# A change to a kernel

A Trainium2 kernel in raw Bass. Each change is traced through the code before it is run; then its result is given, and at the end why.

## The inputs

From the reference program:

~~~python
kernel_name = 'mk_xattn_ffn_d1_seqx_r4_e6dd6f'
~~~

The reference program's inputs, by name, type and shape:

~~~text
x: float32 [32, 128, 512]
ctx_2048: float32 [32, 128, 512]
mask_Bx1xSxS_fk0: float32 [32, 1, 128, 128]
L0_xattn_Wq: float32 [512, 512]
L0_xattn_Wk: float32 [512, 512]
L0_xattn_Wv: float32 [512, 512]
L0_xattn_Wo: float32 [512, 512]
L0_xattn_gate: float32 [1, 32, 1, 1]
L0_ffn_router_w: float32 [8, 512]
L0_ffn_w1: float32 [8, 704, 512]
L0_ffn_w2: float32 [8, 512, 352]
~~~

## The kernel

This version passes the check below. Parts that the changes do not touch are left out, as marked.

~~~python
from contextlib import ExitStack
import numpy as np
import concourse.bass as bass
from concourse import mybir
F32, F32R, F16 = mybir.dt.float32, mybir.dt.float32r, mybir.dt.float16
BF16, I32, U32 = mybir.dt.bfloat16, mybir.dt.int32, mybir.dt.uint32
ALU, ACT, AX = mybir.AluOpType, mybir.ActivationFunctionType, mybir.AxisListType
P = 128
NB = 32
T = NB * P
D = 512
NC_ = D // P
NH = 32
HD = D // NH
NE = 8
F = 352
FCH = [(0, 128), (128, 128), (256, 96)]
WS = 64.0
YS = 16.0
EPS = 1e-5
# ... lines 21 to 26 stand in the diff
TERMS = ((0, 0), (0, 1), (1, 0))
class Batch:
    def __init__(self, it, off, unroll=2):
        self.it, self.off, self.unroll = it, off, unroll
        self.n = unroll * it + off
        self.par = off % 2
    def shift(self, d):
        return Batch(self.it, self.off + d, self.unroll)
    def use(self, buffers):
        return self.unroll // buffers * self.it + self.off // buffers
class Event:
    def __init__(self, sem, per=1):
        self.sem, self.per = sem, per
    def at(self, batch, k=None):
        value = self.per * batch.n + (self.per if k is None else k)
        return max(value, 0) if isinstance(value, int) else value
# ... lines 43 to 47 left out
    def at(self, batch):
        value = 16 * batch.use(len(self.sems)) + 16
        return max(value, 0) if isinstance(value, int) else value
def attention_phase(nc, ctx, dram, keep):
    def sb(name, shape, dt):
        return ctx.enter_context(nc.sbuf_tensor(name, shape, dt))
    def ps(name, shape, dt):
        return ctx.enter_context(nc.psum_tensor(name, shape, dt))
    def ev(name, per=1):
        return Event(keep["semaphores"].enter_context(nc.semaphore(name)), per)
    def ld(name, n):
        return Loaded([keep["semaphores"].enter_context(nc.semaphore(f"{name}{k}")) for k in range(n)])
    w1s, count, ident16, held = keep["w1s"], keep["count"], keep["ident16"], keep["held"]
    entry, tab = keep["entry"], keep["tab"]
    wst = keep["wst"]
    iot, slot, tiles, ends, ex, begin, valid, at, exi, ati = keep["slots"]
    wts = keep["qkv"] + [sb("w_o", [P, NC_, 2, D], F16)]
    wq, wk, wv, wo = wts
    identr = sb("identr", [P, P], F32R)
# ... lines 67 to 73 stand in the diff
    xin = sb("xin", [P, 2, D], F32)
    xres = sb("xres", [P, 2, D], F32)
    cin = sb("cin", [P, D], F32)
    msk = sb("msk", [P, 2, P], F32)
    mskp = sb("mskp", [P, 2, 2, P], F32R)
    stat = sb("stat", [P, 2, 8], F32)
    mv = sb("mv", [P, 2, 4], F32)
    mhalf = sb("mhalf", [P, 1], F32)
    scale = sb("scale", [P, 1], F32)
    xcs = sb("xcs", [P, 2, D], F16)
    xT = sb("xT", [P, 2, NC_, P], F16)
    cT = sb("cT", [P, 2, NC_, P], F16)
    t1 = sb("t1", [P, D], F32)
    t2 = sb("t2", [P, D], F32)
    qs = sb("qs", [P, NH, 4, HD], F16)
    ks = sb("ks", [P, NH, 4, HD], F16)
    aks = sb("aks", [P, NH, 4, HD], F16)
    qz = sb("qz", [P, PAIRS, 2, P], F16)
    kk = sb("kk", [P, 2, PAIRS, P], F16)
    kst, akst = kk[:, 0], kk[:, 1]
    vv = sb("vv", [P, 2, 2, NH, VW], F32)
    mx = sb("mx", [P, 2, NH], F32)
    mr = sb("mr", [P, 2, NH], F32)
# ... lines 97 to 103 stand in the diff
    x2 = sb("x2", [P, D], F32)
    ohs = sb("ohs", [P, 2, D], F16)
    hT = sb("hT", [P, 2, NC_, P], F16)
    rwf = sb("rwf", [P, NC_, NE], F32)
    rw = sb("rw", [P, NC_, 2, NE], F16)
    lg = sb("lg", [P, NE], F32)
    top = sb("top", [P, 8], F32)
    key = sb("key", [P, 2, NE], F32)
    lowest = sb("lowest", [P, 2], F32)
    gap = sb("gap", [P, 4], F32)
    w2nd = sb("w2nd", [P, 1], F32)
    iota8 = sb("iota8", [P, NE], F32)
    ebase = sb("ebase", [P, NE], F32)
    oh = sb("oh", [P, 2, NE], F32)
    sel = sb("sel", [P, NE], BF16)
    unsel = sb("unsel", [P, NE], F32)
    wsel = sb("wsel", [P, NE], F32)
    tok = sb("tok", [P, 2], F32)
    pos = sb("pos", [P, NE], F32)
# ... lines 123 to 129 stand in the diff
    def half(bank):
        return bank[:, :].bitcast(F16).rearrange("p (a n) -> p a n", a=8)
    x_in, c_in, m_in, w_in = ld("x_in", 2), ld("c_in", 1), ld("m_in", 2), ld("w_in", 1)
    out_st, h2_st = ld("out_st", 1), ld("h2_st", 1)
    list_st, list_held = ev("list_st", 16 * NE), ev("list_held")
    const_in, wt_in = ld("const_in", 1), [ld(f"wt_in{k}", 1) for k in range(4)]
    pool_c, dve_c, act_c = ev("pool_c"), ev("dve_c"), ev("act_c")
    iot_d = ev("iot_d")
    wt_hi, wt_lo = ev("wt_hi"), ev("wt_lo")
    x_part = ev("x_part", 2)
    x_ve, x_rs, x_kept, x_n = (ev(n) for n in ("x_ve", "x_rs", "x_kept", "x_n"))
    x_hi, x_lo, x_tp, x_T = ev("x_hi"), ev("x_lo"), ev("x_tp"), ev("x_T")
    c_hi, c_lo, c_tp, c_T = ev("c_hi"), ev("c_lo"), ev("c_tp"), ev("c_T")
    ak_p, av_p, q_p, k_p, v_p = (ev(n) for n in ("ak_p", "av_p", "q_p", "k_p", "v_p"))
    ak_hi, ak_lo, av_v, v_v = ev("ak_hi"), ev("ak_lo"), ev("av_v"), ev("v_v")
    q_t1, q_t2, q_r, q_hi, q_lo = (ev(n) for n in ("q_t1", "q_t2", "q_r", "q_hi", "q_lo"))
    k_t1, k_t2, k_r, k_hi, k_lo = (ev(n) for n in ("k_t1", "k_t2", "k_r", "k_hi", "k_lo"))
    m_hi, m_lo = ev("m_hi"), ev("m_lo")
    w_sc, w_hi, w_lo = ev("w_sc"), ev("w_hi"), ev("w_lo")
    stk_t, stk_o = ev("stk_t", GROUPS), ev("stk_o", GROUPS)
# ... lines 150 to 155 stand in the diff
    h_ve, h_rs, h_n, h_hi, h_lo = (ev(n) for n in ("h_ve", "h_rs", "h_n", "h_hi", "h_lo"))
    h_tp, h_T, r_p, r_lg = (ev(n) for n in ("h_tp", "h_T", "r_p", "r_lg"))
    r_pick = ev("r_pick", 10)
    r_gap, r_ex, r_weigh = ev("r_gap"), ev("r_ex"), ev("r_weigh", 4)
    r_sel, r_un, r_row = (ev(n) for n in ("r_sel", "r_un", "r_row"))
    f_p, f_c, f_pos, f_cnt, f_step = ev("f_p"), ev("f_c"), ev("f_pos"), ev("f_cnt"), ev("f_step", 4)
    block = ctx.enter_context(nc.Block())
    A0 = Batch(0, 0)
    def walk(eng, step, first, last):
        def near(b, lacks):
            step(b, *(None if d in lacks else b.shift(d) for d in (-2, -1, 1, 2)))
# ... lines 167 to 177 left out
    def heads(t):
        return t[:, :].rearrange("p (h d) -> p h d", d=HD)
    def twice(t):
        return heads(t).unsqueeze(2).to_broadcast([P, NH, 2, HD])
    def slice_of(n, part):
        return w1s[:, bass.ds(n.n, 1), part, :].rearrange("p a n -> p (a n)")
    def m_bank():
        return md[0][:, :].bitcast(BF16)[:, 0:2 * P].rearrange(
            "p (a n) -> p a n", a=2)
    @block.sync
    def _(sp):
        def load_x(n):
# ... lines 190 to 192 left out
            sp.dma_start(xin[:, n.par, :], source).then_inc(x_in.sem(n), 16)
# ... lines 194 to 197 left out
        def load_m(n):
# ... lines 199 to 201 left out
            sp.dma_start(msk[:, n.par, :], source).then_inc(m_in.sem(n), 16)
# ... lines 203 to 213 left out
        for k, n in enumerate((0, 1, 2, 3)):
            stage = keep["stage"](n)
            sp.dma_start(stage, dram["w"][n]).then_inc(wt_in[n].sems[0], 16)
            if k == 0:
# ... lines 218 to 221 left out
                sp.dma_start(tg[:, :], dram["gate"].to_broadcast([P, NH])).then_inc(const_in.sems[0], 16)
# ... lines 223 to 246 left out
    def _(pool):
        marks = [0]
        def const(ins):
            ins.then_inc(pool_c.sem, 1)
            marks[0] += 1
            pool.wait_ge(pool_c.sem, marks[0])
        const(pool.memset(mhalf[:, :], -0.5))
        const(pool.memset(held[:, 2:4], 1.0))
        const(pool.memset(scale[:, :], WS))
        const(pool.memset(identf[:, :], 1.0))
        const(pool.affine_select(out=identf[:, :], in_=identf[:, :], compare_op=ALU.is_equal, fill=0.0,
                                 base=0, pattern=[[-1, P]], channel_multiplier=1))
# ... lines 259 to 265 stand in the diff
            const(pool.affine_select(out=hsel[:, :], in_=hsel[:, :], compare_op=ALU.not_equal, fill=1.0,
                                     base=-NH * part, pattern=[[-1, NH]], channel_multiplier=1))
        const(pool.iota(posi[:, 0:NE], pattern=[[1, NE]], base=0, channel_multiplier=0))
        const(pool.tensor_copy(iota8[:, :], posi[:, 0:NE]))
        const(pool.iota(posi[:, 0:1], pattern=[[1, 1]], base=0, channel_multiplier=1))
        const(pool.tensor_copy(tok[:, 0:1], posi[:, 0:1]))
        const(pool.tensor_scalar(tok[:, 1:2], tok[:, 0:1], -1.0, float(T - 1), ALU.mult, ALU.add))
        const(pool.tensor_scalar(ebase[:, :], iota8[:, :], float(T), None, ALU.mult))
        const(pool.memset(count[:, :], 0.0))
        def stage_a(n):
            pool.wait_ge(x_ve.sem, x_ve.at(n))
            pool.tensor_tensor(mv[:, 0, 3:4], mv[:, 0, 2:3], mhalf[:, :], ALU.pow).then_inc(x_rs.sem, 1)
        def x_low(n):
            pool.wait_ge(x_hi.sem, x_hi.at(n))
            pool.tensor_tensor(xcs[:, 1, :], nat[:, :], xcs[:, 0, :], ALU.subtract).then_inc(x_lo.sem, 1)
        def keep_x(n):
            pool.wait_ge(x_in.sem(n), x_in.at(n))
            pool.wait_ge(x_2.sem, x_2.at(n.shift(-2)))
            one = held[:, 2:3].to_broadcast([P, D])
            pool.tensor_tensor(xres[:, n.par, :], xin[:, n.par, :], one, ALU.mult).then_inc(x_kept.sem, 1)
        def rotate(n, e1, e2, er, eh, el, high, rest):
            pool.wait_ge(e1.sem, e1.at(n))
            pool.wait_ge(e2.sem, e2.at(n))
            pool.tensor_tensor(t1[:, :], t1[:, :], t2[:, :], ALU.add).then_inc(er.sem, 1)
# ... lines 290 to 304 left out
                stage_a(m)
                x_low(m)
            if c:
                enter_lists(c)
        def w_slice(n):
            pool.wait_ge(w_in.sem(n), w_in.at(n))
            by = scale[:, :].to_broadcast([P, 2 * F])
            pool.tensor_tensor(wst[:, :], wst[:, :], by, ALU.mult).then_inc(w_sc.sem, 1)
            pool.wait_ge(w_hi.sem, w_hi.at(n))
            pool.wait_ge(w_sc.sem, w_sc.at(n))
            pool.tensor_tensor(slice_of(n, 1), wst[:, :], slice_of(n, 0),
# ... lines 316 to 322 stand in the diff
            pool.tensor_tensor(mv[:, 1, 3:4], mv[:, 1, 2:3], mhalf[:, :], ALU.pow).then_inc(h_rs.sem, 1)
        def enter_lists(n):
            pool.wait_ge(f_pos.sem, f_pos.at(n))
            pool.wait_ge(r_row.sem, r_row.at(n))
            pool.wait_ge(list_held.sem, list_held.at(n.shift(-1)))
            pool.tensor_tensor(held[:, 1:2], held[:, 2:3], held[:, 2:3], ALU.add).then_inc(list_held.sem, 1)
            for e in range(NE):
                pool.indirect_dma_start(
                    out=dram["lists"], out_offset=bass.IndirectOffsetOnAxis(ap=posi[:, e:e + 1], axis=0),
                    in_=row[:, e, :], in_offset=None).then_inc(list_st.sem, 16)
        def first(n):
# ... lines 334 to 349 left out
    def _(act):
        def x_high(n):
            act.wait_ge(x_n.sem, x_n.at(n))
            act.wait_ge(c_tp.sem, c_tp.at(n.shift(-1)))
            act.activation(xcs[:, 0, :], nat[:, :], ACT.Copy).then_inc(x_hi.sem, 1)
        def ctx_hi(n):
            act.wait_ge(c_in.sem(n), c_in.at(n))
            act.wait_ge(x_tp.sem, x_tp.at(n))
            act.activation(xcs[:, 0, :], cin[:, :], ACT.Copy).then_inc(c_hi.sem, 1)
        act.wait_ge(const_in.sem(A0), const_in.at(A0.shift(2)))
        act.activation(tg[:, :], tg[:, :], ACT.Tanh).then_inc(act_c.sem, 1)
        for k, n in enumerate((0, 1, 2, 3)):
            act.wait_ge(wt_in[n].sem(A0), wt_in[n].at(A0))
            act.activation(wts[n][:, :, 0, :], keep["stage"](n), ACT.Copy, scale=WS).then_inc(wt_hi.sem, 1)
# ... lines 364 to 366 left out
        act.activation(rw[:, :, 0, :], rwf[:, :, :], ACT.Copy, scale=WS).then_inc(act_c.sem, 1)
        def x_turned(n):
            act.wait_ge(x_tp.sem, x_tp.at(n))
            act.wait_ge(v_p.sem, v_p.at(n.shift(-1)))
            act.activation(xT[:, :, :, :].rearrange("p a c n -> p (a c) n"), half(ma[0]),
                           ACT.Copy).then_inc(x_T.sem, 1)
        def ctx_turned(n):
            act.wait_ge(c_tp.sem, c_tp.at(n))
            act.wait_ge(av_p.sem, av_p.at(n.shift(-1)))
            act.activation(cT[:, :, :, :].rearrange("p a c n -> p (a c) n"), half(ma[0]),
                           ACT.Copy).then_inc(c_T.sem, 1)
        def ak_high(n):
            act.wait_ge(ak_p.sem, ak_p.at(n))
            act.wait_ge(stk_t.sem, stk_t.at(n.shift(-1)))
            act.activation(aks[:, :, 0:4:2, :], twice(ma[1]), ACT.Copy, scale=1 / WS).then_inc(ak_hi.sem, 1)
        def adapter_values(n):
            act.wait_ge(av_p.sem, av_p.at(n))
            act.wait_ge(av_pe.sem, av_pe.at(n.shift(-2)))
            act.activation(vv[:, n.par, 1, :, 0:HD], heads(ma[1]), ACT.Copy, scale=1 / WS).then_inc(av_v.sem, 1)
        def mask_hi(n):
            act.wait_ge(m_in.sem(n), m_in.at(n))
            act.wait_ge(t_pe.sem, t_pe.at(n.shift(-2)))
            act.activation(mskp[:, n.par, 0, :], msk[:, n.par, :], ACT.Copy).then_inc(m_hi.sem, 1)
        def q_high(n):
            act.wait_ge(q_r.sem, q_r.at(n))
            act.wait_ge(stk_t.sem, stk_t.at(n.shift(-1)))
            act.activation(qs[:, :, 0:2, :], twice(t1), ACT.Copy).then_inc(q_hi.sem, 1)
        def k_high(n):
            act.wait_ge(k_r.sem, k_r.at(n))
            act.wait_ge(stk_t.sem, stk_t.at(n.shift(-1)))
            act.activation(ks[:, :, 0:4:2, :], twice(t1), ACT.Copy).then_inc(k_hi.sem, 1)
        def own_values(n):
            act.wait_ge(v_p.sem, v_p.at(n))
            act.wait_ge(av_pe.sem, av_pe.at(n.shift(-2)))
            act.activation(vv[:, n.par, 0, :, 0:HD], heads(ma[0]), ACT.Copy, scale=1 / WS).then_inc(v_v.sem, 1)
        def stack_out(n, g):
            act.wait_ge(t_pe.sem, t_pe.at(n.shift(-1), 2 * g + 2))
            act.wait_ge(stk_t.sem, stk_t.at(n, g + 1))
            bank, pairs = half(ma[g % 2]), slice(2 * g, 2 * g + 2)
            for j in range(2):
                r = slice(64 * j, 64 * j + 64)
                act.activation(qz[r, pairs, j, :], bank[r, 0:2], ACT.Copy)
            keys = bank[:, 2:6].rearrange("p (k a) n -> p k a n", k=2)
            act.activation(kk[:, :, pairs, :], keys, ACT.Copy).then_inc(stk_o.sem, 1)
        def exps(n, u):
            path = u % 2
# ... lines 413 to 418 stand in the diff
        def out_hi(n):
            act.wait_ge(n_o.sem, n_o.at(n))
            act.wait_ge(h_tp.sem, h_tp.at(n.shift(-1)))
            act.wait_ge(h2_st.sem(n.shift(-1)), h2_st.at(n.shift(-1)))
            act.activation(ohs[:, 0, :], nat[:, :], ACT.Copy).then_inc(o_hi.sem, 1)
        def out_T(n):
            act.wait_ge(o_tp.sem, o_tp.at(n))
            act.wait_ge(o_p.sem, o_p.at(n.shift(-1)))
            act.activation(oT[:, :, :, :].rearrange("p a c n -> p (a c) n"), half(md[0]),
                           ACT.Copy).then_inc(o_T.sem, 1)
        def h_high(n):
            act.wait_ge(h_n.sem, h_n.at(n))
            act.wait_ge(o_tp.sem, o_tp.at(n))
            act.activation(ohs[:, 0, :], nat[:, :], ACT.Copy).then_inc(h_hi.sem, 1)
        def h_transposed(n):
            act.wait_ge(h_tp.sem, h_tp.at(n))
            act.wait_ge(r_p.sem, r_p.at(n.shift(-1)))
            act.activation(hT[:, :, :, :].rearrange("p a c n -> p (a c) n"), half(md[0]), ACT.Copy).then_inc(h_T.sem, 1)
        def router_exp(n):
            act.wait_ge(r_gap.sem, r_gap.at(n))
            act.activation(gap[:, 1:2], gap[:, 0:1], ACT.Exp, scale=1 / WS).then_inc(r_ex.sem, 1)
# ... lines 440 to 445 stand in the diff
                        mask_hi(n)
                    w_slice(b)
                if u == 1 and d:
                    out_hi(d)
                if u == 2 and n:
                    q_high(n)
                if u == 2 and c:
                    router_exp(c)
                if u == 3 and n:
                    ctx_turned(n)
                if u == 3 and d:
                    out_T(d)
                if u == 4 and n:
                    k_high(n)
                if u == 5 and d:
                    h_high(d)
                if u == 6 and n:
                    ak_high(n)
                if u == 7 and d:
                    h_transposed(d)
                if u == 11 and m:
# ... lines 467 to 472 stand in the diff
            if m:
                x_turned(m)
        def first(n):
            mask_hi(n)
            x_turned(n)
            ctx_hi(n)
            q_high(n)
            ctx_turned(n)
            k_high(n)
            ak_high(n)
            x_high(n.shift(1))
# ... lines 484 to 497 left out
    def _(dve):
# ... lines 499 to 501 left out
        def mask_lo(n):
            dve.wait_ge(m_hi.sem, m_hi.at(n))
            dve.tensor_tensor(mskp[:, n.par, 1, :], msk[:, n.par, :], mskp[:, n.par, 0, :].bitcast(F32),
                              ALU.subtract).then_inc(m_lo.sem, 1)
        def x_low(n):
            dve.wait_ge(x_hi.sem, x_hi.at(n))
            dve.tensor_tensor(xcs[:, 1, :], nat[:, :], xcs[:, 0, :], ALU.subtract).then_inc(x_lo.sem, 1)
        def stats_x(n):
            dve.wait_ge(x_in.sem(n), x_in.at(n))
            dve.bn_stats(stat[:, 0, 0:6], xin[:, n.par, :]).then_inc(x_part.sem, 1)
            dve.wait_ge(x_part.sem, x_part.at(n, 1))
            dve.memset(held[:, 0:1], 0.0)
            dve.bn_aggr(mv[:, 0, 0:2], stat[:, 0, 0:6]).then_inc(x_part.sem, 1)
            dve.wait_ge(x_part.sem, x_part.at(n, 2))
            dve.tensor_scalar(mv[:, 0, 2:3], mv[:, 0, 1:2], EPS, None, ALU.add).then_inc(x_ve.sem, 1)
        def norm_x(n):
            dve.wait_ge(x_rs.sem, x_rs.at(n))
            dve.wait_ge(h_hi.sem, h_hi.at(n.shift(-3)))
            dve.wait_ge(h_lo.sem, h_lo.at(n.shift(-3)))
            dve.tensor_scalar(nat[:, :], xin[:, n.par, :], mv[:, 0, 0:1], mv[:, 0, 3:4], ALU.subtract,
# ... lines 522 to 527 stand in the diff
        for k, n in enumerate((0, 1, 2, 3)):
            if k == 0:
                stats_x(A0)
                norm_x(A0)
            if k == 1:
                x_low(A0)
                mask_lo(A0)
            dve.wait_ge(wt_hi.sem, k + 1)
            dve.scalar_tensor_tensor(out=wts[n][:, :, 1, :], in0=keep["stage"](n), scalar=WS,
                                     in1=wts[n][:, :, 0, :], op0=ALU.mult, op1=ALU.subtract).then_inc(wt_lo.sem, 1)
        dve.wait_ge(act_c.sem, 2)
        dve.scalar_tensor_tensor(out=rw[:, :, 1, :], in0=rwf[:, :, :], scalar=WS, in1=rw[:, :, 0, :],
                                 op0=ALU.mult, op1=ALU.subtract).then_inc(dve_c.sem, 1)
        dve.wait_ge(const_in.sem(A0), const_in.at(A0.shift(2)))
        def ak_low(n):
            dve.wait_ge(ak_hi.sem, ak_hi.at(n))
            for j in range(2):
                i = dve.scalar_tensor_tensor(out=aks[:, :, 2 * j + 1, :], in0=heads(ma[1]), scalar=1 / WS,
                                             in1=aks[:, :, 0, :], op0=ALU.mult, op1=ALU.subtract)
            i.then_inc(ak_lo.sem, 1)
        def rotate(n, tab, bank, proj, e1, e2, free):
            dve.wait_ge(proj.sem, proj.at(n))
            free()
            cos = rope[:, tab, :].unsqueeze(1).to_broadcast([P, NH, HD])
            dve.tensor_tensor(heads(t1), heads(bank), cos, ALU.mult).then_inc(e1.sem, 1)
            for j in range(2):
                a, z = slice(8 * j, 8 * j + 8), slice(8 - 8 * j, 16 - 8 * j)
                sin = rope[:, tab + 1, a].unsqueeze(1).to_broadcast([P, NH, HD // 2])
                i = dve.tensor_tensor(heads(t2)[:, :, a], heads(bank)[:, :, z], sin, ALU.mult)
# ... lines 557 to 562 left out
        def rotate_k(n):
            def free():
                dve.wait_ge(q_lo.sem, q_lo.at(n))
                dve.wait_ge(q_hi.sem, q_hi.at(n))
            rotate(n, 2, ma[1], k_p, k_t1, k_t2, free)
        def maxima(n, g):
            dve.wait_ge(s_pe.sem, s_pe.at(n, g + 1))
            dve.wait_ge(s_own.sem, s_own.at(n, g))
            dve.tensor_reduce(mx[:, 1, 4 * g:4 * g + 4], sm[1][:, :, :], AX.X, ALU.max).then_inc(s_ad.sem, 1)
            for j in range(4):
                h = 4 * g + j
# ... lines 574 to 580 stand in the diff
            p3 = [mp[:, :, k, :] for k in range(3)]
            dve.tensor_scalar(p3[0], mx[:, :, :], -1.0, None, ALU.mult).then_inc(m_part.sem, 1)
            dve.wait_ge(m_part.sem, m_part.at(n, 1))
            dve.scalar_tensor_tensor(out=mr[:, :, :], in0=mx[:, :, :], scalar=-1.0, in1=p3[0],
                                     op0=ALU.mult, op1=ALU.subtract).then_inc(m_part.sem, 1)
            dve.wait_ge(m_part.sem, m_part.at(n, 2))
            dve.tensor_copy(p3[1], mr[:, :, :]).then_inc(m_part.sem, 1)
            dve.wait_ge(m_part.sem, m_part.at(n, 3))
# ... lines 589 to 608 stand in the diff
                dve.wait_ge(x_hi.sem, x_hi.at(x_batch))
                dve.wait_ge(x_lo.sem, x_lo.at(x_batch))
            dve.wait_ge(n_o1.sem, n_o1.at(n))
# ... lines 612 to 618 stand in the diff
        def residual(n):
            dve.wait_ge(o_p.sem, o_p.at(n))
            dve.wait_ge(x_kept.sem, x_kept.at(n))
            dve.wait_ge(out_st.sem(n.shift(-1)), out_st.at(n.shift(-1)))
            dve.scalar_tensor_tensor(out=x2[:, :], in0=md[1][:, :], scalar=1 / WS, in1=xres[:, n.par, :],
                                     op0=ALU.mult, op1=ALU.add).then_inc(x_2.sem, 1)
            dve.wait_ge(x_2.sem, x_2.at(n))
            dve.bn_stats(stat[:, 1, 0:6], x2[:, :]).then_inc(h_part.sem, 1)
            dve.wait_ge(h_part.sem, h_part.at(n, 1))
            dve.memset(held[:, 0:1], 0.0)
            dve.bn_aggr(mv[:, 1, 0:2], stat[:, 1, 0:6]).then_inc(h_part.sem, 1)
            dve.wait_ge(h_part.sem, h_part.at(n, 2))
            dve.tensor_scalar(mv[:, 1, 2:3], mv[:, 1, 1:2], EPS, None, ALU.add).then_inc(h_ve.sem, 1)
        def norm_h(n):
# ... lines 633 to 635 left out
            dve.tensor_scalar(nat[:, :], x2[:, :], mv[:, 1, 0:1], mv[:, 1, 3:4], ALU.subtract,
                              ALU.mult).then_inc(h_n.sem, 1)
        def h_low(n):
            dve.wait_ge(h_hi.sem, h_hi.at(n))
            dve.tensor_tensor(ohs[:, 1, :], nat[:, :], ohs[:, 0, :], ALU.subtract).then_inc(h_lo.sem, 1)
        def router_logits(n):
            dve.wait_ge(r_p.sem, r_p.at(n))
            dve.tensor_copy(lg[:, :], md[1][:, 0:NE]).then_inc(r_lg.sem, 1)
        def router_top(n):
# ... lines 645 to 649 left out
            for k in range(2):
# ... lines 651 to 653 left out
                dve.tensor_tensor(key[:, k, :], key[:, k, :], iota8[:, :], ALU.add).then_inc(r_pick.sem, 1)
                dve.wait_ge(r_pick.sem, r_pick.at(n, 3 + 4 * k))
                if k:
                    dve.scalar_tensor_tensor(out=key[:, k, :], in0=oh[:, 0, :], scalar=2.0 * NE,
                                             in1=key[:, k, :], op0=ALU.mult, op1=ALU.add).then_inc(r_pick.sem, 1)
# ... lines 659 to 661 left out
                dve.tensor_scalar(oh[:, k, :], iota8[:, :], -float(NE), lowest[:, k:k + 1], ALU.add,
                                  ALU.is_equal).then_inc(r_pick.sem, 1)
                dve.wait_ge(r_pick.sem, r_pick.at(n, 5 + 5 * k))
            dve.wait_ge(f_p.sem, f_p.at(n.shift(-1)))
            dve.tensor_tensor(sel[:, :], oh[:, 0, :], oh[:, 1, :], ALU.add).then_inc(r_sel.sem, 1)
        def router_counts(n):
            dve.wait_ge(f_p.sem, f_p.at(n))
            dve.tensor_tensor(pos[:, :], md[1][:, 0:NE], count[:, :], ALU.add).then_inc(f_c.sem, 1)
            dve.wait_ge(f_c.sem, f_c.at(n))
            dve.tensor_tensor(count[:, :], md[1][:, NE:2 * NE], count[:, :], ALU.add).then_inc(f_cnt.sem, 1)
        def router_weights(n):
            dve.wait_ge(r_ex.sem, r_ex.at(n))
            dve.tensor_scalar(gap[:, 2:3], gap[:, 1:2], 1.0, None, ALU.add).then_inc(r_weigh.sem, 1)
            dve.wait_ge(r_weigh.sem, r_weigh.at(n, 1))
            dve.reciprocal(gap[:, 3:4], gap[:, 2:3]).then_inc(r_weigh.sem, 1)
# ... lines 677 to 682 left out
            dve.tensor_copy(row[:, :, :].bitcast(I32)[:, :, 0], tok[:, 0:1].to_broadcast([P, NE]))
            dve.scalar_tensor_tensor(out=row[:, :, 1], in0=oh[:, 1, :], scalar=w2nd[:, :], in1=wsel[:, :],
                                     op0=ALU.mult, op1=ALU.add).then_inc(r_row.sem, 1)
            dve.tensor_scalar(unsel[:, :], sel[:, :], -1.0, 1.0, ALU.mult, ALU.add).then_inc(r_un.sem, 1)
            dve.wait_ge(r_un.sem, r_un.at(n))
            dve.scalar_tensor_tensor(out=pos[:, :], in0=unsel[:, :], scalar=tok[:, 1:2], in1=pos[:, :],
                                     op0=ALU.mult, op1=ALU.add).then_inc(f_step.sem, 1)
            dve.wait_ge(f_step.sem, f_step.at(n, 1))
            dve.tensor_tensor(pos[:, :], pos[:, :], ebase[:, :], ALU.add).then_inc(f_step.sem, 1)
            dve.wait_ge(f_step.sem, f_step.at(n, 2))
            dve.tensor_copy(posi[:, :], pos[:, :]).then_inc(f_pos.sem, 1)
            dve.tensor_tensor(key[:, :, :], oh[:, :, :], pos[:, :].unsqueeze(1).to_broadcast([P, 2, NE]),
                              ALU.mult).then_inc(f_step.sem, 1)
            dve.wait_ge(f_step.sem, f_step.at(n, 3))
            dve.tensor_reduce(entry[:, bass.ds(n.n, 1), :].rearrange("p a k -> p (a k)"), key[:, :, :], AX.X,
                              ALU.add)
            dve.tensor_scalar(tok[:, 0:1], tok[:, 0:1], float(P), None, ALU.add)
            dve.tensor_scalar(tok[:, 1:2], tok[:, 1:2], float(-P), None, ALU.add).then_inc(f_step.sem, 1)
            dve.wait_ge(f_step.sem, f_step.at(n, 4))
        def step(b, c, d, n, m):
# ... lines 703 to 712 left out
            if c:
                router_top(c)
                router_counts(c)
            if n:
                rotate_k(n)
            if c:
                router_weights(c)
            values_out(b, 0)
            if d:
                residual(d)
                norm_h(d)
# ... lines 724 to 749 stand in the diff
            rotate_k(n)
            ak_low(n)
            stats_x(n.shift(1))
            norm_x(n.shift(1))
            for g in range(GROUPS):
                maxima(n, g)
            neg_max(n)
        def last(n):
            norm_out(n)
            sum_out(n, None)
            router_top(n.shift(-1))
# ... lines 761 to 771 left out
        def experts_slots():
# ... lines 773 to 784 left out
            table(dve.tensor_copy(steps[:, 1:NE, :], steps[:, 0:1, :].to_broadcast([P, NE - 1, T // P])))
            table(dve.tensor_tensor(steps[:, :, :], count[:, :].unsqueeze(2).to_broadcast([P, NE, T // P]),
                                    steps[:, :, :], ALU.is_gt))
            table(dve.tensor_reduce(tiles[:, :], steps[:, :, :], AX.X, ALU.add))
            table(dve.tensor_tensor_scan(ends[:, :], tiles[:, :], tiles[:, :], 0.0, ALU.add, ALU.bypass))
            table(dve.tensor_tensor(past[:, :, :], ends[:, :].unsqueeze(1).to_broadcast([P, SLOTS, NE]),
                                    slot[:, :].unsqueeze(2).to_broadcast([P, SLOTS, NE]), ALU.is_le))
            table(dve.tensor_tensor(past2[:, :, :], past[:, :, :],
                                    tiles[:, :].unsqueeze(1).to_broadcast([P, SLOTS, NE]), ALU.mult))
            table(dve.tensor_reduce(ex[:, :], past[:, :, :], AX.X, ALU.add))
            table(dve.tensor_reduce(begin[:, :], past2[:, :, :], AX.X, ALU.add))
# ... lines 796 to 798 left out
            table(dve.scalar_tensor_tensor(out=at[:, :], in0=ex[:, :], scalar=float(T // P), in1=at[:, :],
                                           op0=ALU.mult, op1=ALU.add))
# ... lines 801 to 805 left out
    def _(pe):
# ... lines 807 to 861 left out
        def scores(n, g):
# ... lines 863 to 865 left out
            for path, keys, used in ((1, akst, s_ad), (0, kst, s_own)):
                pe.wait_ge(used.sem, used.at(n, g))
                for j in range(4):
                    h = 4 * g + j
                    i = pe.matmul(sm[path][:, j, :], qz[:, h // 2, h % 2, :], keys[:, h // 2, :],
                                  start=True, stop=True)
            i.then_inc(s_pe.sem, 1)
        def max_turn(n):
            pe.wait_ge(mp3.sem, mp3.at(n))
            for path in range(2):
                i = pe.transpose(m_bank()[0:3 * NH, path, :], mp[:, path, :, :].rearrange("p a h -> p (a h)"),
                                 ident_bf[:, :])
            i.then_inc(mp_t.sem, 1)
        def scores_T(n, u):
            g, path = u // 2, u % 2
# ... lines 881 to 886 left out
            bank, keys = st[path], (kst, akst)[path]
# ... lines 888 to 891 left out
            if path == 0:
                for part in range(2):
                    pe.matmul(bank[:, :, :], mskp[:, n.par, part, :],
                              identr[:, :].unsqueeze(1).to_broadcast([P, 4, P]), start=False, stop=False,
                              skip_group_check=True)
            for j in range(4):
                h = 4 * g + j
                i = pe.matmul(bank[:, j, :], hsel[:, h:h + 1].to_broadcast([3 * NH, P]), mT[:, path, :],
                              start=False, stop=(j == 3), skip_group_check=True)
            i.then_inc(t_pe.sem, 1)
        def values(n, u):
            g, path = u // 2, u % 2
            pe.wait_ge(p_ex.sem, p_ex.at(n, u + 1))
            if u == 0:
# ... lines 906 to 917 stand in the diff
            transposes(md[0], ohs).then_inc(o_tp.sem, 1)
        def out_project(n):
            pe.wait_ge(o_T.sem, o_T.at(n))
            pe.wait_ge(f_cnt.sem, f_cnt.at(n.shift(-1)))
            pe.wait_ge(f_c.sem, f_c.at(n.shift(-1)))
            project(md[1], oT, wo).then_inc(o_p.sem, 1)
        def h_turn(n):
            pe.wait_ge(h_lo.sem, h_lo.at(n))
            pe.wait_ge(h_hi.sem, h_hi.at(n))
            transposes(md[0], ohs).then_inc(h_tp.sem, 1)
        def router(n):
            pe.wait_ge(h_T.sem, h_T.at(n))
            project(md[1], hT, rw, NE).then_inc(r_p.sem, 1)
# ... lines 931 to 937 stand in the diff
                if u == 1 and n:
                    q(n)
                if u == 2 and n:
                    k(n)
                    ctx_turn(n)
                if u == 2 and d:
                    out_turn(d)
                if u == 3 and c:
                    places(c)
                if u == 4 and d:
                    out_project(d)
                if u == 5 and n:
                    ak(n)
                if u == 7 and d:
# ... lines 952 to 957 stand in the diff
                    scores(n, u - 9)
                if u:
                    values(b, u - 1)
            values(b, 2 * GROUPS - 1)
            if n:
# ... lines 963 to 968 stand in the diff
                max_turn(n)
        def first(n):
            pe.wait_ge(dve_c.sem, 1)
            x_turn(n)
            wait_weight(1)
            q(n)
            wait_weight(2)
            k(n)
            ctx_turn(n)
            ak(n)
            stack(n, 0)
# ... lines 980 to 997 left out
def expert_phase(nc, ctx, dram, keep):
    def sb(name, shape, dt):
        return ctx.enter_context(nc.sbuf_tensor(name, shape, dt))
    def ps(name, shape, dt):
        return ctx.enter_context(nc.psum_tensor(name, shape, dt))
    def sem(name):
        return keep["semaphores"].enter_context(nc.semaphore(name))
    def ev(name, per=1):
        return Event(sem(name), per)
    w1s, count, ident16, held = keep["w1s"], keep["count"], keep["ident16"], keep["held"]
    entry, tab = keep["entry"], keep["tab"]
    iot, slot, tiles, ends, ex, begin, valid, at, exi, ati = keep["slots"]
# ... lines 1010 to 1029 left out
    y1 = [[ps(f"y1_{k}{j}", [P, 512], F32) for j in range(2)] for k in range(2)]
    px = ps("px", [P, 8, P], F16)
    py = ps("py", [P, 8, P], F16)
    y2 = [ps(f"y2_{k}", [P, 512], F32) for k in range(2)]
    w2_in = keep["w2_in"]
    w2_hi, w2_lo = ev("w2_hi"), ev("w2_lo")
# ... lines 1036 to 1038 left out
    gather_held = ev("gather_held")
    kept_in = ev("kept_in", 16)
    x2_in, o_st = (Loaded([sem(f"{n}{k}") for k in range(LB)]) for n in ("x2_in", "o_st"))
    res_in = [Event(sem(f"res_in{k}"), 32) for k in range(LB)]
    i_cp, res_held, sum_1, sum_2 = ev("i_cp"), ev("res_held"), ev("sum_1"), ev("sum_2")
    w_row, g_tp, g_T, gate_p, up_p, g_silu, y_a, y_hi, y_lo, y_tp, y_T, y_p, y_o = (
        ev(n) for n in ("w_row", "g_tp", "g_T", "gate_p", "up_p", "g_silu", "y_a", "y_hi", "y_lo", "y_tp",
# ... lines 1046 to 1120 left out
    def _(pool):
        def step(s, is_first, is_last):
# ... lines 1123 to 1125 left out
            pool.tensor_tensor(held[:, 0:1], held[:, 2:3], held[:, 2:3], ALU.add).then_inc(gather_held.sem, 1)
            pool.indirect_dma_start(
                out=hg[:, s.par, :, :].rearrange("p a n -> p (a n)"), out_offset=None, in_=dram["h2_rows"],
# ... lines 1129 to 1133 left out
        def results(n):
# ... lines 1135 to 1137 left out
            pool.tensor_tensor(held[:, 1:2], held[:, 2:3], held[:, 2:3], ALU.add).then_inc(res_held.sem, 1)
# ... lines 1139 to 1145 left out
    def _(act):
        def rows_turned(s):
            act.wait_ge(g_tp.sem, g_tp.at(s))
            act.wait_ge(up_p.sem, up_p.at(s.shift(-2)))
            act.activation(hgT[:, s.par, :, :, :].rearrange("p a c n -> p (a c) n"), px[:, :, :],
                           ACT.Copy).then_inc(g_T.sem, 1)
        for e in range(NE):
            act.wait_ge(w2_in[e % LB], 32 * (e // LB) + 32)
            act.activation(w2s[:, e, 0:2, 0, :], w2f[e % LB][:, 0:2, :], ACT.Copy, scale=WS).then_inc(w2_hi.sem, 1)
            act.activation(w2s[0:96, e, 2, 0, :], w2f[e % LB][0:96, 2, :], ACT.Copy, scale=WS).then_inc(w2_hi.sem, 1)
            if e == LB - 1:
                rows_turned(Batch(0, 0, LB))
        def step(s, is_first, is_last):
            act.wait_ge(gate_p.sem, gate_p.at(s))
            act.wait_ge(y_a.sem, y_a.at(s.shift(-1)))
            act.activation(sg[:, :], y1[s.par][0][:, 0:F], ACT.Silu, scale=1 / WS).then_inc(g_silu.sem, 1)
# ... lines 1162 to 1165 left out
            act.activation(yp[:, 0, :], ya[:, :], ACT.Copy).then_inc(y_hi.sem, 1)
# ... lines 1167 to 1170 left out
        def expert_out(s):
# ... lines 1172 to 1174 left out
            act.activation(yo[s.off % LB][:, :], y2[s.par][:, :], ACT.Copy, scale=wrow[:, s.par:s.par + 1]
# ... lines 1176 to 1178 left out
    def _(dve):
# ... lines 1180 to 1190 left out
        def result_rows():
            table(dve.tensor_scalar(last_of[:, :], slot[:, 1:NE], float(T), None, ALU.mult))
            table(dve.tensor_scalar(shift[:, :], tiles[:, 0:NE - 1], float(P), -float(T), ALU.mult, ALU.add))
            entries = entry[:, :, :].rearrange("p b k -> p (b k)")
            table(dve.tensor_tensor(beyond[:, :, :], entries.unsqueeze(2).to_broadcast([P, 2 * NB, NE - 1]),
                                    last_of[:, :].unsqueeze(1).to_broadcast([P, 2 * NB, NE - 1]), ALU.is_ge))
            table(dve.tensor_tensor(beyond[:, :, :], beyond[:, :, :],
                                    shift[:, :].unsqueeze(1).to_broadcast([P, 2 * NB, NE - 1]), ALU.mult))
            table(dve.tensor_reduce(moved[:, :], beyond[:, :, :], AX.X, ALU.add))
            table(dve.tensor_tensor(moved[:, :], moved[:, :], entries, ALU.add))
            table(dve.tensor_copy(res_row[:, :], moved[:, :]))
        def step(s, is_first, is_last):
            dve.wait_ge(l_in.sem(s), l_in.at(s))
            dve.wait_ge(y_o.sem, y_o.at(s.shift(-2)))
            dve.scalar_tensor_tensor(out=wrow[:, s.par:s.par + 1], in0=lrow[:, s.off % LB, 1:2],
# ... lines 1206 to 1211 left out
            dve.scalar_tensor_tensor(out=ya[:, :], in0=y1[s.par][1][:, 0:F], scalar=YS / WS, in1=sg[:, :],
# ... lines 1213 to 1228 left out
        def add(n):
# ... lines 1230 to 1238 left out
            dve.tensor_tensor(yo[n.off % LB][:, :], rows, res[n.off % LB][:, 0, :],
                              ALU.add).then_inc(sum_1.sem, 1)
            dve.wait_ge(sum_1.sem, sum_1.at(n))
            dve.tensor_tensor(yo[n.off % LB][:, :], yo[n.off % LB][:, :], res[n.off % LB][:, 1, :],
                              ALU.add).then_inc(sum_2.sem, 1)
        walk_tokens(dve, numbers, add)
    @block.tensor
    def _(pe):
        def turn_rows(s):
            pe.wait_ge(g_in.sem(s), g_in.at(s))
            pe.wait_ge(g_T.sem, g_T.at(s.shift(-1)))
            for part in range(2):
                for c in range(NC_):
                    i = pe.transpose(px[:, part * NC_ + c, :], hg[:, s.par, part, c * P:(c + 1) * P], ident16[:, :])
            i.then_inc(g_tp.sem, 1)
        def inner(s, j, e):
# ... lines 1255 to 1257 left out
            for a, z in TERMS:
                for c in range(NC_):
                    w = w1s[:, bass.ds(e * NC_ + c, 1), z, j * F:(j + 1) * F].rearrange("p a n -> p (a n)")
                    i = pe.matmul(y1[s.par][j][:, 0:F], hgT[:, s.par, a, c, :], w, start=(n == 0), stop=(n == 11))
# ... lines 1262 to 1270 left out
        def outer(s, e):
# ... lines 1272 to 1274 left out
            for a, z in TERMS:
                for k, (f0, fn) in enumerate(FCH):
                    w = w2s[0:fn, bass.ds(e, 1), k, z, :].rearrange("p a n -> p (a n)")
                    i = pe.matmul(y2[s.par][:, :], yT[0:fn, a, k, :], w, start=(n == 0), stop=(n == 8))
# ... lines 1279 to 1341 left out
def rope_tables():
    inv = 1.0 / 10000.0 ** (np.arange(0, HD, 2, dtype=np.float32) / HD)
# ... lines 1344 to 1346 left out
    q, k = np.float32(HD ** -0.5 / WS), np.float32(1 / WS)
    return np.stack([cos * q, sin * q, cos * k, sin * k], 1)
def kernel(x, ctx_2048, mask_Bx1xSxS_fk0, L0_xattn_Wq, L0_xattn_Wk, L0_xattn_Wv, L0_xattn_Wo, L0_xattn_gate,
# ... lines 1350 to 1356 left out
    arrays = {
        "x": np.asarray(x), "ctx": np.asarray(ctx_2048), "mask": np.asarray(mask_Bx1xSxS_fk0).reshape(NB, P, P),
        "wq": chunks(L0_xattn_Wq), "wk": chunks(L0_xattn_Wk), "wv": chunks(L0_xattn_Wv), "wo": chunks(L0_xattn_Wo),
        "gate": np.asarray(L0_xattn_gate).reshape(1, NH), "router": chunks(np.asarray(L0_ffn_router_w).T),
# ... lines 1361 to 1371 left out
~~~

## The check

Each version is built for the chip and then run in the instruction-level simulator with its race detector on. The run must end, and the outputs must be finite and agree with the reference within bounds. A version can fail by a data race, a semaphore race, a deadlock, NaN or inf, wrong values, a read of memory that it has not written, or a refusal by the build. The simulator fills memory that was never written with NaN and refuses most reads of bytes that still belong to an earlier tile. The race detector takes semaphore waits and drains, with what follows from them, as order. Queue order serves between TensorE's matmuls and transposes, except in the row-tile case below; on another engine it does not order a compute instruction's write after an earlier compute instruction's read, whatever the distance. It also counts as data races, when nothing orders them, two engines on one PSUM bank and 32-partition quadrant, reads included; two matmuls from different row tiles of one tiling mode into one bank and quadrant; and two Pool instructions in which different Q7 cores both read or both write the same 16 partitions, the cores being counted from each operand's start partition. A wait on an engine's compute instruction covers its earlier compute instructions. Most reads of SBUF or PSUM bytes last written under another tensor's name are refused, padding included.

## Change 1, to the kernel above

~~~diff
--- before.py
+++ after.py
@@ -21,6 +21,7 @@
 PAIRS = NH // 2
 GROUPS = NH // 4
 VW = HD + 1
+VC = 32
 LB = 4
 SLOTS = 2 * T // P + NE - 1
 TAB = 16
@@ -67,7 +68,7 @@
     identf = sb("identf", [P, P], F32)
     ident_bf = sb("ident_bf", [P, P], BF16)
     tri = sb("tri", [P, P], BF16)
-    ones = sb("ones", [P, P], BF16)
+    ones = sb("ones", [P, 2], BF16)
     hsel = sb("hsel", [3 * NH, NH], BF16)
     rope = sb("rope", [P, 4, HD], F32)
     tg = sb("tg", [P, NH], F32)
@@ -97,7 +98,8 @@
     mp = sb("mp", [P, 2, 3, NH], BF16)
     mT = sb("mT", [3 * NH, 2, P], BF16)
     pr = sb("pr", [P, 2, 4, P], F32)
-    avs = sb("avs", [P, NH, 2, VW], F32)
+    avs = sb("avs", [P, 2, NH, VW], F32)
+    avT = sb("avT", [P, 4, P], F32)
     rc = sb("rc", [P, NH, 2], F32)
     nat = sb("nat", [P, D], F32)
     oT = sb("oT", [P, 2, NC_, P], F16)
@@ -123,7 +125,8 @@
     posi = sb("posi", [P, NE], I32)
     row = sb("row", [P, NE, 2], F32)
     st = [ps(f"st{k}", [P, 4, P], F32) for k in range(2)]
-    av = [ps(f"av{k}", [P, 8, 2, VW], F32) for k in range(2)]
+    vT = ps("vT", [P, 4, P], F32)
+    av = ps("av", [P, 4, P], F32)
     ma = [ps(f"ma{k}", [P, 512], F32) for k in range(2)]
     md = [ps(f"md{k}", [P, 512], F32) for k in range(2)]
     sm = [bank[:, :].rearrange("p (a n) -> p a n", a=4) for bank in md]
@@ -150,6 +153,7 @@
     s_pe, s_ad, s_own = ev("s_pe", GROUPS), ev("s_ad", GROUPS), ev("s_own", GROUPS)
     m_part, mp3, mp_t, m_T = ev("m_part", 4), ev("mp3"), ev("mp_t"), ev("m_T")
     t_pe, p_ex, av_pe, av_s = ev("t_pe", 2 * GROUPS), ev("p_ex", 2 * GROUPS), ev("av_pe", 2 * GROUPS), ev("av_s", 4)
+    v_T, v_back = ev("v_T", 4), ev("v_back", 4)
     n_rc, n_rg, n_o1, n_o2, n_o = (ev(n) for n in ("n_rc", "n_rg", "n_o1", "n_o2", "n_o"))
     o_hi, o_lo, o_tp, o_T, o_p, x_2 = (ev(n) for n in ("o_hi", "o_lo", "o_tp", "o_T", "o_p", "x_2"))
     h_part = ev("h_part", 2)
@@ -259,7 +263,7 @@
         const(pool.memset(vv[:, :, :, :, HD:VW], 1.0))
         const(pool.memset(qz[:, :, :, :], 0.0))
         const(pool.memset(ones[:, :], 1.0))
-        const(pool.affine_select(out=tri[:, :], in_=ones[:, :], compare_op=ALU.is_gt, fill=0.0,
+        const(pool.affine_select(out=tri[:, :], in_=ones[:, 0:1].to_broadcast([P, P]), compare_op=ALU.is_gt, fill=0.0,
                                  base=0, pattern=[[1, P]], channel_multiplier=-1))
         const(pool.memset(hsel[:, :], 0.0))
         for part in range(3):
@@ -316,7 +320,7 @@
                                ALU.subtract).then_inc(w_lo.sem, 1)
         def own_out(n):
             pool.wait_ge(n_rc.sem, n_rc.at(n))
-            pool.tensor_tensor(avs[:, :, 0, 0:HD], avs[:, :, 0, 0:HD],
+            pool.tensor_tensor(avs[:, 0, :, 0:HD], avs[:, 0, :, 0:HD],
                                rc[:, :, 0:1].to_broadcast([P, NH, HD]), ALU.mult).then_inc(n_o1.sem, 1)
         def norm_h(n):
             pool.wait_ge(h_ve.sem, h_ve.at(n))
@@ -413,6 +417,10 @@
             act.wait_ge(t_pe.sem, t_pe.at(n, u + 1))
             act.wait_ge(av_pe.sem, av_pe.at(n, u - 1))
             act.activation(pr[:, path, :, :], st[path][:, :, :], ACT.Exp).then_inc(p_ex.sem, 1)
+        def values_T(n, o):
+            act.wait_ge(av_pe.sem, av_pe.at(n, 4 * o + 4))
+            act.wait_ge(v_back.sem, v_back.at(n, o))
+            act.activation(avT[:, :, :], vT[:, :, :], ACT.Copy).then_inc(v_T.sem, 1)
         def w_slice(n):
             act.wait_ge(w_sc.sem, w_sc.at(n))
             act.activation(slice_of(n, 0), wst[:, :], ACT.Copy).then_inc(w_hi.sem, 1)
@@ -440,6 +448,8 @@
         def step(b, c, d, n, m):
             for u in range(2 * GROUPS):
                 exps(b, u)
+                if u >= 5 and u % 4 == 1:
+                    values_T(b, u // 4 - 1)
                 if u == 0:
                     if n:
                         ctx_hi(n)
@@ -467,6 +477,7 @@
                     x_high(m)
                 if u >= 8 and n:
                     stack_out(n, u - 8)
+            values_T(b, 3)
             if n:
                 own_values(n)
                 adapter_values(n)
@@ -522,6 +533,7 @@
                               ALU.mult).then_inc(x_n.sem, 1)
         pool_c_all = 20
         dve.wait_ge(pool_c.sem, pool_c_all)
+        dve.memset(vT[:, :, :], 0.0)
         dve.tensor_copy(ident16[:, :], identf[:, :]).then_inc(dve_c.sem, 1)
         dve.tensor_copy(identr[:, :], identf[:, :]).then_inc(dve_c.sem, 1)
         dve.tensor_copy(ident_bf[:, :], identf[:, :]).then_inc(dve_c.sem, 1)
@@ -574,7 +586,7 @@
                 i = dve.tensor_tensor_reduce(sm[0][:, j, :], sm[0][:, j, :], msk[:, n.par, :], 1.0, -3.4028235e38,
                                              ALU.add, ALU.max, mx[:, 0, h:h + 1])
             i.then_inc(s_own.sem, 1)
-        def neg_max(n):
+        def neg_max(n, b=None):
             dve.wait_ge(s_own.sem, s_own.at(n))
             dve.wait_ge(s_ad.sem, s_ad.at(n))
             dve.wait_ge(mp_t.sem, mp_t.at(n.shift(-1)))
@@ -589,20 +601,23 @@
             dve.tensor_tensor(mr[:, :, :], mr[:, :, :], p3[1], ALU.subtract).then_inc(m_part.sem, 1)
             dve.wait_ge(m_part.sem, m_part.at(n, 4))
             dve.tensor_copy(p3[2], mr[:, :, :]).then_inc(mp3.sem, 1)
+            if b:
+                values_out(b, 3)
             dve.wait_ge(mp_t.sem, mp_t.at(n))
             dve.tensor_copy(mT[:, :, :], m_bank()[0:3 * NH]).then_inc(m_T.sem, 1)
         def values_out(n, o):
-            dve.wait_ge(av_pe.sem, av_pe.at(n, 4 * o + 4))
+            dve.wait_ge(v_back.sem, v_back.at(n, o + 1))
             if o == 0:
                 dve.wait_ge(n_o.sem, n_o.at(n.shift(-1)))
-            dve.tensor_copy(avs[:, 8 * o:8 * o + 8, :, :], av[o % 2][:, :, :, :]).then_inc(av_s.sem, 1)
+            dve.tensor_copy(avs[:, :, 8 * o:8 * o + 8, :], av[:, :, :].rearrange(
+                "p (a g) (j c) -> p a (g j) c", a=2, c=VC)[:, :, :, 0:VW]).then_inc(av_s.sem, 1)
         def norm_out(n):
             dve.wait_ge(av_s.sem, av_s.at(n))
-            dve.reciprocal(rc[:, :, :], avs[:, :, :, HD]).then_inc(n_rc.sem, 1)
+            dve.reciprocal(rc[:, :, :], avs[:, :, :, HD].rearrange("p a h -> p h a")).then_inc(n_rc.sem, 1)
             dve.wait_ge(n_rc.sem, n_rc.at(n))
             dve.tensor_tensor(rc[:, :, 1], rc[:, :, 1], tg[:, :], ALU.mult).then_inc(n_rg.sem, 1)
             dve.wait_ge(n_rg.sem, n_rg.at(n))
-            dve.tensor_tensor(avs[:, :, 1, 0:HD], avs[:, :, 1, 0:HD],
+            dve.tensor_tensor(avs[:, 1, :, 0:HD], avs[:, 1, :, 0:HD],
                               rc[:, :, 1:2].to_broadcast([P, NH, HD]), ALU.mult).then_inc(n_o2.sem, 1)
         def sum_out(n, x_batch):
             if x_batch:
@@ -612,7 +627,7 @@
             dve.wait_ge(n_o2.sem, n_o2.at(n))
             dve.wait_ge(h_hi.sem, h_hi.at(n.shift(-1)))
             dve.wait_ge(h_lo.sem, h_lo.at(n.shift(-1)))
-            dve.tensor_tensor(heads(nat), avs[:, :, 0, 0:HD], avs[:, :, 1, 0:HD], ALU.add).then_inc(n_o.sem, 1)
+            dve.tensor_tensor(heads(nat), avs[:, 0, :, 0:HD], avs[:, 1, :, 0:HD], ALU.add).then_inc(n_o.sem, 1)
         def out_low(n):
             dve.wait_ge(o_hi.sem, o_hi.at(n))
             dve.tensor_tensor(ohs[:, 1, :], nat[:, :], ohs[:, 0, :], ALU.subtract).then_inc(o_lo.sem, 1)
@@ -724,26 +739,25 @@
                 h_low(d)
             if n:
                 ak_low(n)
-            values_out(b, 1)
             if d:
                 router_logits(d)
             if m:
                 stats_x(m)
             if n:
                 maxima(n, 0)
+            values_out(b, 1)
             if m:
                 norm_x(m)
             if n:
-                maxima(n, 1)
-                maxima(n, 2)
+                for g in range(1, 5):
+                    maxima(n, g)
             values_out(b, 2)
             if n:
-                for g in range(3, 7):
+                for g in range(5, 8):
                     maxima(n, g)
-            values_out(b, 3)
-            if n:
-                maxima(n, 7)
-                neg_max(n)
+                neg_max(n, b)
+            else:
+                values_out(b, 3)
         def first(n):
             rotate_q(n)
             ctx_lo(n)
@@ -906,12 +920,18 @@
                 pe.wait_ge(av_v.sem, av_v.at(n))
                 pe.wait_ge(v_v.sem, v_v.at(n))
             if u % 4 == 0:
-                pe.wait_ge(av_s.sem, av_s.at(n, u // 4 - 1))
+                pe.wait_ge(v_T.sem, v_T.at(n, u // 4))
             for j in range(4):
                 h = 4 * g + j
-                i = pe.matmul(av[g // 2 % 2][:, h % 8, path, :], pr[:, path, j, :], vv[:, n.par, path, h, :],
-                              start=True, stop=True)
+                i = pe.matmul(vT[VC * j:VC * j + VW, 2 * path + g % 2, :], vv[:, n.par, path, h, :],
+                              pr[:, path, j, :], start=True, stop=True)
             i.then_inc(av_pe.sem, 1)
+        def values_back(n, o):
+            pe.wait_ge(v_T.sem, v_T.at(n, o + 1))
+            pe.wait_ge(av_s.sem, av_s.at(n, o))
+            for k in range(4):
+                i = pe.transpose(av[:, k, :], avT[:, k, :], identf[:, :])
+            i.then_inc(v_back.sem, 1)
         def out_turn(n):
             pe.wait_ge(o_hi.sem, o_hi.at(n))
             pe.wait_ge(o_lo.sem, o_lo.at(n))
@@ -931,7 +951,7 @@
         def places(n):
             pe.wait_ge(r_sel.sem, r_sel.at(n))
             pe.matmul(md[1][:, 0:NE], tri[:, :], sel[:, :], start=True, stop=True)
-            pe.matmul(md[1][:, NE:2 * NE], ones[:, :], sel[:, :], start=True, stop=True).then_inc(f_p.sem, 1)
+            pe.matmul(md[1][:, NE:2 * NE], ones[:, 0:1].to_broadcast([P, P]), sel[:, :], start=True, stop=True).then_inc(f_p.sem, 1)
         def step(b, c, d, n, m):
             for u in range(2 * GROUPS):
                 scores_T(b, u)
@@ -952,6 +972,8 @@
                     h_turn(d)
                 if u == 8 and d:
                     router(d)
+                if u >= 6 and u % 4 == 2:
+                    values_back(b, u // 4 - 1)
                 if u >= 8 and n:
                     stack(n, u - 8)
                 if u >= 9 and n:
@@ -963,6 +985,7 @@
                 scores(n, GROUPS - 1)
                 v(n)
                 avp(n)
+            values_back(b, 3)
             if m:
                 x_turn(m)
             if n:
~~~

### Trace

1. Hunks in order.
- `VC = 32` is added.
- `ones` shrinks from [P, P] to [P, 2].
- `avs` becomes [P, 2, NH, VW], and `avT` [P, 4, P] F32 (2 KiB per partition) is new.
- PSUM: two `av` banks become `vT` and `av`.
- Semaphores `v_T` and `v_back` (4 per batch) are new.
- Pool: `tri` reads a broadcast of `ones`; `own_out` uses the new `avs` axes.
- ACT: `values_T` is added, called after `exps` at u = 5, 9, 13 and after the loop.
- DVE: `memset(vT)`; `neg_max(n, b)` carries `values_out(b, 3)`; `values_out` waits on `v_back`; `norm_out` and `sum_out` are re-indexed; the calls are reordered.
- PE: `values` swaps its operands; `values_back` is added at u = 6, 10, 14 and after `avp`; `places` broadcasts `ones`.

2. Space. PSUM: `st` 2, `vT` 1, `av` 1, `ma` 2, `md` 2, which makes 8 banks of 2 KiB, exactly the PSUM. The SBUF tensors themselves grow by 2048 - 252 = 1796 bytes; the total cannot be formed from the printed lines. The attention phase shows about 106 semaphores with the two new ones.

3. Is the swapped product right? Before, `pr` was stationary and gave [query, channel]. Now `vv[:, n.par, path, h, :]` is [128, 17] and `pr[:, path, j, :]` is [128, 128], so the output is [17, 128], channel by query. The output slice `VC * j:VC * j + VW` is 0:17, 32:49, 64:81, 96:113. The Trainium skill's TensorE page allows output starts at 0/32/64/96, which choose the column tile. Each output fits one tile of 32 columns. K is 128, so all share one row tile. Shapes and placement agree.

4. Is slot `2 * path + g % 2` consistent with the reader? For o = 1, u = 4..7: (g 2, path 0) gives 0, (2, 1) gives 2, (3, 0) gives 1, (3, 1) gives 3. After the transpose, `av[:, k, 32j + c]` holds path k // 2, g parity k % 2, head j. The rearrange splits k into (a g) and columns into (j c). Strides 128 for g and 32 for j with j = 4 merge into one step of 32. Merged index 4g' + j lands in `avs` head 8o + 4g' + j, which equals 4g + j. For h = 13: g = 3, j = 1, o = 1, merged index 5, 8 + 5 = 13. Shapes are [P, 2, 8, 17] on both sides.

5. ACT reads all of `vT`, but the matmuls write 17 of each 32 partitions. Who writes partitions 17..31? `dve.memset(vT[:, :, :], 0.0)` stands before the `ident16` copy with its `dve_c` increment. PE's `first` begins with `pe.wait_ge(dve_c.sem, 1)`, and that wait covers the earlier memset. A matmul leaves inactive partitions' data alone, so they stay 0. Each `start=True` clears bits of its quadrant's whole bank, as the skill's PSUM page has it, but no output here accumulates across instructions, so neighbouring slots keep their data. The gap rows are therefore finite zeros when transposed.

6. Does the fp32 transpose have legal operands? `avT`, `identf` and `av` are all F32, and `identf` is finished by Pool before `pool_c` reaches 20, which DVE waits for before raising `dve_c`. All 128 columns of each `av` slot are written before DVE reads 17 of each 32.

7. Buffer reuse on `vT`. `values` at u = 0, 4, 8, 12 waits `v_T.at(n, u // 4)`: 4n, 4n+1, 4n+2, 4n+3, the count after every earlier ACT copy. `values_T(n, o)` waits `av_pe.at(n, 4 * o + 4)`, so PE has finished those four groups, and PE cannot start the next before the copy. PE and ACT share the bank, and these waits order their accesses.

8. Reuse on `avT` and `av`. ACT waits `v_back.at(n, o)`, meaning the previous four transposes have read `avT`. PE waits `v_T.at(n, o + 1)` for new data and `av_s.at(n, o)` for DVE's previous read of `av`. DVE waits `v_back.at(n, o + 1)`. For batch 0, o = 0 the values are 0, 1, 0, 1; for batch 5, o = 3 they are 23, 24, 23, 24. One buffer each suffices.

9. `avs` overwrites: `values_out(n, 0)` keeps `n_o.at(n.shift(-1))`, and `n_o` follows `n_o1` and `n_o2`, so Pool's `own_out` has also finished. `norm_out` waits `av_s.at(n)` = 4n + 4. Its reciprocal input is rearranged to [P, NH, 2], matching `rc`. Pool touches `avs[:, 0, :, 0:HD]` and DVE `avs[:, 1, :, 0:HD]`: disjoint.

10. Progress up to u = 7. PE at u = 5 issues `scores_T(b, 5)`, then `values(b, 4)`, which waits for `values_T(b, 0)`. ACT reaches that after `exps(b, 5)`, needing `t_pe` 6 and `av_pe` 4, both issued. The copy stands before `h_high(d)`, which depends on DVE past `values_out(b, 0)`. PE then reaches u = 6 and `values_back(b, 0)`, needing `av_s` = 4b from `values_out(b-1, 3)`. DVE continues to `h_low(d)`, which serves `h_turn(d)` at u = 7.

11. Middle. `maxima(n, 0)` needs `scores(n, 0)` at u = 9. `values_out(b, 1)` needs `values_back(b, 1)` at u = 10, which stands before `scores(n, 1)` and needs only `values_T(b, 1)` from after `exps` 9 and `av_s` 4b+1. `norm_x(m)` follows, and ACT asks for it only at u = 11 in `x_high(m)`. `maxima` 1..4 need scores through u = 13; `values_out(b, 2)` needs the transposes of u = 14, which precede `scores(n, 5)`. That order has no cycle.

12. End. `values(b, 15)` precedes `scores(n, 7)`, so `values_T(b, 3)` can run before ACT's `own_values(n)`. `scores(n, 7)` needs `maxima(n, 6)`, already ahead of `neg_max`. Could `values_out(b, 3)` block `max_turn(n)`? It comes after `mp3` is raised and before the `mp_t.at(n)` wait, while PE runs `values_back(b, 3)` before `x_turn(m)` and `max_turn(n)`. Both sides go through. `v` and `avp` have left-out waits, but ACT's `stack_out` work precedes this point.

13. First and last trips. `first` calls `neg_max(n)` with b None, and no values exist yet. A `Batch` defines no truth method in the printed lines, so `if b:` holds for batch 0. In the last step n is None: DVE takes the `else`, and PE and ACT issue group 3 unconditionally. Each counter gets 4 per batch.

14. `ones` broadcasts: column 0 is written by `memset` before both reads. `hsel[:, h:h + 1].to_broadcast(...)` is already a stationary operand of this form; a step of 0 also lies inside the fast-load range on the TensorE page. The [P, P] shape serves both users, and the number of `const` calls is unchanged, so `pool_c_all = 20` stands.

15. No fault was found. The riskiest new access is ACT's full read of `vT` with its gap rows, closed by the memset ordered through `pe.wait_ge(dve_c.sem, 1)`. Second is the chain with single buffers, closed by placing `values_T` before `h_high` and `values_back(b, 3)` before `max_turn`. Remaining doubt is the SBUF total and the left-out waits. The forecast is that the version passes.

Verdict before the run: it passes the check (chance of passing: 85 in 100).

### Result

The version passed the check. It also gave the right result on a Trainium2 chip.

## Why change 1 passed

A near version deadlocked:

~~~text
DeadlockException: Deadlock detected!
simulate(): machine quiescent with 46 timeline(s) still parked — deadlock:
  core 0 I-2355: parked on SemWait { wait: SyncWait { sync_type: semaphore, id: 177, ant_name: Some("v_back"), wait_mode: sem_ge_imm, wait_value: Some(2), wait_reg: None }, receive_overhead_ns: 7 }
  core 0 I-350: parked on SemWait { wait: SyncWait { sync_type: semaphore, id: 127, ant_name: Some("x_ve"), wait_mode: sem_ge_imm, wait_value: Some(3), wait_reg: None }, receive_overhead_ns: 35 }
[cut]
~~~

From that version to this one:

~~~diff
--- before.py
+++ after.py
@@ -587,5 +587,5 @@
                                              ALU.add, ALU.max, mx[:, 0, h:h + 1])
             i.then_inc(s_own.sem, 1)
-        def neg_max(n):
+        def neg_max(n, b=None):
             dve.wait_ge(s_own.sem, s_own.at(n))
             dve.wait_ge(s_ad.sem, s_ad.at(n))
@@ -602,4 +602,6 @@
             dve.wait_ge(m_part.sem, m_part.at(n, 4))
             dve.tensor_copy(p3[2], mr[:, :, :]).then_inc(mp3.sem, 1)
+            if b:
+                values_out(b, 3)
             dve.wait_ge(mp_t.sem, mp_t.at(n))
             dve.tensor_copy(mT[:, :, :], m_bank()[0:3 * NH]).then_inc(m_T.sem, 1)
@@ -738,5 +740,4 @@
             if n:
                 ak_low(n)
-            values_out(b, 1)
             if d:
                 router_logits(d)
@@ -745,17 +746,17 @@
             if n:
                 maxima(n, 0)
+            values_out(b, 1)
             if m:
                 norm_x(m)
             if n:
-                maxima(n, 1)
-                maxima(n, 2)
+                for g in range(1, 5):
+                    maxima(n, g)
             values_out(b, 2)
             if n:
-                for g in range(3, 7):
+                for g in range(5, 8):
                     maxima(n, g)
-            values_out(b, 3)
-            if n:
-                maxima(n, 7)
-                neg_max(n)
+                neg_max(n, b)
+            else:
+                values_out(b, 3)
         def first(n):
             rotate_q(n)
@@ -972,4 +973,6 @@
                 if u == 8 and d:
                     router(d)
+                if u >= 6 and u % 4 == 2:
+                    values_back(b, u // 4 - 1)
                 if u >= 8 and n:
                     stack(n, u - 8)
@@ -978,6 +981,4 @@
                 if u:
                     values(b, u - 1)
-                if u >= 6 and u % 4 == 2:
-                    values_back(b, u // 4 - 1)
             values(b, 2 * GROUPS - 1)
             if n:
~~~

The tightest place is the order between PE's transposes and scores, and DVE's reads and maxima. `scores(n, g)` waits for `s_ad` and `s_own` of group g - 1, while `values_out(b, o)` waits `v_back.at(n, o + 1)`.

In the near version PE ran `scores(n, 1)` at u = 10 before `values_back(b, 1)`. DVE ran `values_out(b, 1)` before `maxima(n, 0)`. PE therefore needed a maximum that DVE would give only after a transpose PE had not reached.

The message fits. `v_back` wait value 2 is `values_out` of batch 0, o = 1; ACT's `values_T(b, 2)` waits for the same value, but only after `exps(b, 13)`, which a PE stopped at u = 10 does not let it reach. `x_ve` value 3 is Pool waiting for `stats_x(m)` of batch 2, which stood behind the same DVE wait. PE's own parked line is cut, so its place in the cycle is likely, read from the code.

By the code, group 2 held a second cycle: `values_out(b, 2)` stood before `maxima(n, 3)`, while `values_back(b, 2)` stood behind `scores(n, 5)`, which needs `maxima(n, 4)`.

Now `values_back` at u = 10 and 14 precedes `scores(n, 1)` and `scores(n, 5)`. `values_out(b, 1)` follows `maxima(n, 0)`, and `values_out(b, 2)` follows `maxima(n, 4)`. Before u = 14 PE needs only `maxima(n, 3)`. The rule, that each in-order stream must issue what the other's next wait needs, comes from the code. Either move alone was not run.

The trace in hindsight. The forecast was right. Step 11 decided it: it placed `values_back(b, 1)` before `scores(n, 1)` and matched `values_out(b, 2)` to the transposes of u = 14. Step 2's 2048 - 252 = 1796 bytes and 106 attention-phase semaphores recount correctly, but it leaves out the expert phase's semaphores and the SBUF total; the pass settles both. Step 12 rests partly on left-out waits of `v` and `avp`, and step 13 on the left-out rest of `walk` for the last trip. Step 15 ranks the gap rows first and names other lines for the chain than the ones whose order stopped the near version, though step 11 had closed those.

To carry over. When a change adds a transpose and a copy back between two in-order engines that already exchange scores and maxima, write both issue orders side by side for every group and check that each wait's producer stands ahead of anything that needs the waiter's later work.
